# A change to a kernel

A Trainium2 kernel in raw Bass. Each change is traced through the code before it is run; then its result is given, and at the end why.

## The inputs

From the reference program:

~~~python
kernel_name = 'mk_xattn_ffn_d2_seqx_r4_b0ce83'
~~~

The reference program's inputs, by name, type and shape:

~~~text
x: float32 [16, 128, 256]
ctx_768: float32 [16, 128, 192]
L0_xattn_ln1_g: float32 [256]
L0_xattn_ln1_b: float32 [256]
L0_xattn_ln2_g: float32 [192]
L0_xattn_ln2_b: float32 [192]
L0_xattn_Wq: float32 [256, 256]
L0_xattn_bq: float32 [256]
L0_xattn_Wk: float32 [192, 256]
L0_xattn_bk: float32 [256]
L0_xattn_Wv: float32 [192, 256]
L0_xattn_bv: float32 [256]
L0_xattn_Wo: float32 [256, 256]
L0_xattn_bo: float32 [256]
L0_ffn_slot_init: float32 [64, 256]
L0_ffn_slot_scale: float32 [64, 1]
L0_ffn_w1: float32 [128, 512]
L0_ffn_b1: float32 [128]
L0_ffn_w2: float32 [64, 128]
L0_ffn_b2: float32 [64]
L0_ffn_gru_wih: float32 [768, 256]
L0_ffn_gru_whh: float32 [768, 256]
L0_ffn_gru_bih: float32 [768]
L0_ffn_gru_bhh: float32 [768]
L0_ffn_wv: float32 [256, 256]
L0_ffn_bv: float32 [256]
L0_ffn_wo: float32 [256, 256]
L0_ffn_bo: float32 [256]
L0_ffn_tau: float32 [1]
L1_xattn_Wq: float32 [256, 256]
L1_xattn_bq: float32 [256]
L1_xattn_Wk: float32 [192, 256]
L1_xattn_bk: float32 [256]
L1_xattn_Wv: float32 [192, 256]
L1_xattn_bv: float32 [256]
L1_xattn_W1: float32 [256, 512]
L1_xattn_b1: float32 [512]
L1_xattn_W2: float32 [512, 256]
L1_xattn_b2: float32 [256]
L1_ffn_gate_w: float32 [8, 256]
L1_ffn_w13_weight: float32 [8, 1024, 256]
L1_ffn_w2_weight: float32 [8, 256, 512]
~~~

## The kernel

This version passes the check below. Parts that the changes do not touch are left out, as marked.

~~~python
from contextlib import ExitStack
import numpy as np
import concourse.bass as bass
from concourse import mybir
F32 = mybir.dt.float32
ALU = mybir.AluOpType
ACT = mybir.ActivationFunctionType
AXX = mybir.AxisListType.X
P = 128
B, S, D = 16, 128, 256
DC = 192
KD = D // P
GB = 4
GT = GB * S
NG = B // GB
NSLOT, TOPK = 64, 8
NH, HD = 16, 16
HT8 = P // HD
H1 = 2 * D
NE, INTER = 8, 512
NGRP, NPICK = 4, 2
ROW = 268
NT = B * S * NPICK // P + NE - 1
EPS = 1e-5
NEG = -3.0e38
def columns(parts):
    at, out = 0, {}
    for name, n in parts:
        out[name] = (at, n)
        at += n
    return out, at
KEEP, KEEP_N = columns([
# ... lines 33 to 39 left out
KEEP_A = KEEP["w1"][0]
FOLD, FOLD_N = columns([
# ... lines 42 to 44 left out
ROWS, ROWS_N = columns([
    ("bo", D), ("slot_scale", NSLOT), ("b2", NSLOT), ("tau", 1), ("fbo", D), ("abv", D), ("ab2", D),
])
def build(nc, x_d, ctx_d, ctxT_d, keep_d, fold_d, rows_d, experts_d, x3_d, xh_d, sent_d, out_d):
    with ExitStack() as stack:
        def sb(name, shape, dt=F32):
            return stack.enter_context(nc.sbuf_tensor(name, shape, dt))
        def sem(name):
            return stack.enter_context(nc.semaphore(name))
        ps = stack.enter_context(nc.psum_tensor("ps", [P, 8, 512], F32))
        EXP_N = KD * 2 * INTER + INTER // P * D
        experts = sb("experts", [P, NE * EXP_N])
        carve_at = [NE // 2 * EXP_N]
        def carve(n):
            at = carve_at[0]
            carve_at[0] += n
            assert carve_at[0] <= NE * EXP_N
            return experts[:, at:at + n]
# ... lines 63 to 65 left out
        def kept(name, t=1):
            at, n = KEEP[name]
            v = keep[:, at:at + n]
            return v.rearrange("p (t n) -> p t n", t=t) if t > 1 else v
        def fold(name, t=KD):
            at, n = FOLD[name]
            return ring[:, at:at + n].rearrange("p (t n) -> p t n", t=t)
        def row(name):
            at, n = ROWS[name]
            return rows[:, at:at + n]
# ... lines 76 to 82 left out
        w_col = sb("w_col", [P, KD])
        spread = sb("spread", [P, 2 * KD, P])
        slots = sb("slots", [P, KD, NSLOT])
        slot_mean = sb("slot_mean", [P, KD])
        b1_col = sb("b1_col", [P, 1])
# ... lines 88 to 91 left out
        fvo_row = sb("fvo_row", [P, D])
        a, b, c, d, e, f, XT0, X0, XH0 = (carve(1024) for _ in range(9))
        KT, Q1, YT = (carve(1024).rearrange("p (t n) -> p t n", t=KD) for _ in range(3))
        X0, XH0 = (v.rearrange("p (t n) -> p t n", t=GB) for v in (X0, XH0))
        X1, XH3, X4, XH4 = (sb(t, [P, GB, D]) for t in ("X1", "XH3", "X4", "XH4"))
        V1 = sb("V1", [P, GB, 2, D])
        spare_hf = sb("HF", [P, H1 // P * GT])
        spare_ot = sb("OT", [P, KD * GT])
        def split(v, t):
            return v.rearrange("p (t n) -> p t n", t=t)
        HF, OT, xT0 = split(spare_hf[:, :], H1 // P), split(spare_ot[:, :], KD), split(XT0, KD)
        xT1 = sb("xT1", [P, KD, GT])
        C = split(a[:, 0:GB * DC], GB)
        CH, CT, Q, V = split(b, GB), split(c, KD), split(d, KD), split(e, GB)
        PR, PT = split(f[:, 0:512], GB), split(f[:, 512:1024], GB)
        HT = f[:, 0:512]
        LG, LK, EX, MK = (split(a[:, 256 * n:256 * n + 256], GB) for n in range(4))
        AL, RW = split(b[:, 0:256], GB), b[:, 256:512]
        AT = b[:, 512:1024].rearrange("p (h o n) -> p h o n", h=2, o=2)
        GI, NN = split(c[:, 0:512], KD), split(c[:, 512:1024], KD)
        RZ = split(d, 2)
        DF, SN = split(e[:, 0:512], KD), split(e[:, 512:1024], KD)
        SV = split(f[:, 512:1024], 2)
        KB = [split(ring[:, 1024 * n:1024 * n + 1024], HT8) for n in range(2)]
        PP = [split(ring[:, 1024 * n:1024 * n + 1024], HT8) for n in range(2, 4)]
        PQ = [split(ring[:, 1024 * n:1024 * n + 1024], HT8) for n in range(4, 6)]
# ... lines 118 to 122 left out
        mark = sb("mark", [P, 1])
# ... lines 124 to 127 left out
        rc = [sb(f"rc{n}", [P, P]) for n in range(2)]
        gl = sb("gl", [P, B, NE])
        XA = ring[:, 0:B * ROW].rearrange("p (b n) -> p b n", b=B)
# ... lines 131 to 149 left out
        XI = [keep[:, at + ROW * n:at + ROW * (n + 1)] for n in range(2)]
        at += 2 * ROW
        XIT = [keep[:, at + D * n:at + D * n + D].rearrange("p (k n) -> p k n", k=KD) for n in range(2)]
        at += 2 * D
        HA = [keep[:, at + INTER * n:at + INTER * n + INTER] for n in range(2)]
        HAT = [keep[:, at + INTER * n:at + INTER * n + INTER].rearrange("p (k n) -> p k n", k=INTER // P) for n in range(2, 4)]
        YO = [spare_ot[:, D * n:D * n + D] for n in range(2)]
# ... lines 157 to 165 left out
        fold_ps, fold_ok = sem("fold_ps"), sem("fold_ok")
# ... lines 167 to 180 left out
        LAST, UNITS = NG - 1, 2 * GB
        XT_PS, Y_PS = ps[:, 4, 0:D], [ps[:, 5 + u, 0:D] for u in range(2)]
        def tiles_of(eng, step):
            with eng.Fori(0, (NT - 3) // 2) as m:
                step(2 * m + 1, 1, m)
                step(2 * m + 2, 0, m + 1)
        def bank(k):
            return ps[:, k, :]
        def halves(k):
            return ps[:, k:k + 2, :].rearrange("p t (h n) -> p (t h) n", h=2)
        block = stack.enter_context(nc.Block())
        @block.sync
        def _(sp):
            def rows_of(m, first=False):
                if not first:
                    sp.wait_ge(s["x2"], m)
                sp.dma_start(X0, x_g[m]).then_inc(x_in, 16)
                sp.dma_start(C, c_g[m]).then_inc(c_in, 16)
            def context_of(m, first=False):
                if not first:
                    sp.wait_ge(s["v1_ps"], m)
                sp.dma_start(YT, ctxT_d[m]).then_inc(y_in, 16)
            def store(n):
                sp.wait_ge(s["xh4"], n + 1)
                sp.dma_start(x3_g[n], X4[:, :, :]).then_inc(stored, 16)
                sp.dma_start(xh_g[n], XH4[:, :, :]).then_inc(stored, 16)
            rows_of(0, first=True)
# ... lines 208 to 219 left out
            for n in range(NE // 2):
                if n == NE // 2 - 1:
                    sp.wait_ge(s["sc_ps"], UNITS * NG)
                sp.dma_start(experts[:, (NE // 2 + n) * EXP_N:(NE // 2 + n + 1) * EXP_N], experts_d[NE // 2 + n]).then_inc(late_in[n], 16)
            store(LAST)
# ... lines 225 to 229 left out
            def step(t, u, half):
                sp.wait_ge(picked_ok, t + 1)
                sp.wait_ge(xt_ps, t + 1)
                sp.dma_start(XI[u], sent_t[t + 2]).then_inc(xi_in[u], 16)
# ... lines 234 to 239 left out
        def _(pool):
            def root(n, name):
                pool.wait_ge(s["var_" + name], n + 1)
                pool.tensor_tensor(var[name][:, :], var[name][:, :], minus_half[:, :], ALU.pow).then_inc(s["rs_" + name], 1)
            def roots_in(m):
                root(m, "xh")
                pool.memset(CH[:, :, DC:D], 0.0).then_inc(s["ch_pad"], 1)
                root(m, "ch")
            def spread_keys(n, u):
                bb, t = u // 2, u % 2
                if u == 0:
                    pool.wait_ge(s["k"], n + 1)
                if u >= 2:
                    pool.wait_ge(s["sc_ps"], UNITS * n + u - 1)
                pool.tensor_tensor(KB[u % 2], KT[:, t, bb * S:(bb + 1) * S].unsqueeze(1).broadcast_to([P, HT8, S]),
                                   kept("head_mask").unsqueeze(2).broadcast_to([P, HT8, S]), ALU.mult).then_inc(s["kb"], 1)
            def add_bias(n):
                pool.wait_ge(s["xh3"], n + 1)
                pool.tensor_tensor(X1[:, :, :], X1[:, :, :],
                                   row("ab2").unsqueeze(1).broadcast_to([P, GB, D]), ALU.add).then_inc(s["xb"], 1)
            pool.memset(minus_half[:, :], -0.5).then_inc(half_set, 1)
            pool.wait_ge(half_set, 1)
# ... lines 262 to 293 left out
            def add(t, u, half):
                pool.wait_ge(y_ok, t + 3)
                if not isinstance(t, int) or t:
                    pool.wait_ge(added, 16 * t)
                pool.wait_ge(no_ok, t + 1)
                pool.sem_inc(turns, 1)
                pool.indirect_dma_start(out=x3_d, out_offset=bass.IndirectOffsetOnAxis(ap=row_i[u][:, 0:1], axis=0),
                                        in_=YO[u], in_offset=None, compute_op=ALU.add).then_inc(added, 16)
# ... lines 302 to 306 left out
        def _(act):
            def rows_turned(m):
                act.wait_ge(s["xT_ps"], m + 1)
                act.copy(xT0, ps[:, 0:2, :]).then_inc(s["xT"], 1)
            def context_turned(m):
                act.wait_ge(s["cT_ps"], m + 1)
                act.copy(CT[:, 0, :], bank(2))
                act.copy(CT[:, 1, :], bank(0)).then_inc(s["cT"], 1)
            def query(m):
                act.wait_ge(s["q_ps"], m + 1)
                for t in range(KD):
                    ins = act.activation(Q[:, t, :], bank(1 + t), ACT.Identity, bias=q_col[:, t:t + 1], scale=kept("ln2_g")[:, t:t + 1])
                ins.then_inc(s["q"], 1)
            def exp_scores(m):
                act.wait_ge(s["nm"], m + 1)
                for t in range(GB):
                    ins = act.activation(PR[:, t, :], bank(2)[:, t * S:(t + 1) * S], ACT.Exp, bias=nm[:, t:t + 1],
                                         scale=float(D) ** -0.5, accum_out=sm[:, t:t + 1])
                ins.then_inc(s["p"], 1)
            def probs_turned(m):
                act.wait_ge(s["pT_ps"], m + 1)
                act.copy(PT, split(bank(2), GB)).then_inc(s["pT"], 1)
            def rows2_turned(m):
                act.wait_ge(s["xT2_ps"], m + 1)
                act.copy(xT0[:, 0, :], bank(2))
                act.copy(xT0[:, 1, :], bank(0)).then_inc(s["xT2"], 1)
            def hidden(m):
                act.wait_ge(s["h_ps"], m + 1)
                act.activation(HT, bank(1), ACT.Gelu, bias=b1_col[:, 0:1], scale=1.0).then_inc(s["h"], 1)
            def exp_logits(m):
                act.wait_ge(s["top"], m + 1)
                for t in range(GB):
                    ins = act.activation(EX[:, t, :], LG[:, t, :], ACT.Exp, bias=nm[:, t:t + 1], scale=inv_tau[:, 0:1])
                ins.then_inc(s["ex"], 1)
            def shares_turned(m):
                act.wait_ge(s["aT_ps"], m + 1)
                for o in range(2):
                    ins = act.activation(AT[:, :, o, :], bank(0)[:, 0:2 * P].rearrange("p (h n) -> p h n", h=2),
                                         ACT.Copy, scale=kept("half_mask")[:, o:o + 1])
                ins.then_inc(s["aT"], 1)
            def gates(m):
                act.wait_ge(s["rz"], m + 1)
                act.activation(RZ, RZ, ACT.Sigmoid).then_inc(s["rz_act"], 1)
            def candidate(m):
                act.wait_ge(s["n_pre"], m + 1)
                for t in range(KD):
                    ins = act.activation(NN[:, t, :], NN[:, t, :], ACT.Tanh, bias=kept("bih")[:, 4 + t:5 + t], scale=1.0)
                ins.then_inc(s["n_act"], 1)
            def key(n):
                act.wait_ge(s["k_ps"], n + 1)
                for k in range(KD):
                    ins = act.activation(KT[:, k, :], bank(5 + k), ACT.Identity, bias=kept("abk")[:, k:k + 1], scale=1.0)
                ins.then_inc(s["k"], 1)
            def rows3_turned(n):
                act.wait_ge(s["xT3_ps"], n + 1)
                act.copy(xT1[:, :, :], ps[:, 3:5, :]).then_inc(s["xT3"], 1)
            def query1(n):
                act.wait_ge(s["q1_ps"], n + 1)
                for t in range(KD):
                    ins = act.activation(Q1[:, t, :], bank(3 + t), ACT.Identity, bias=kept("abq")[:, t:t + 1], scale=1.0)
                ins.then_inc(s["q1"], 1)
            def exp1(n, u):
                act.wait_ge(s["sub"], UNITS * n + u + 1)
                act.activation(PP[u % 2], PP[u % 2], ACT.Exp, scale=float(HD) ** -0.5).then_inc(s["exp"], 1)
            def probs1_turned(n, u):
                act.wait_ge(s["pt_ps"], UNITS * n + u + 1)
                if u >= 2:
                    act.wait_ge(s["ot_ps"], UNITS * n + u - 1)
                act.copy(PQ[u % 2], ps[:, 5:7, :].rearrange("p t (h n) -> p (t h) n", h=4)).then_inc(s["pt"], 1)
            def hidden1(n):
                act.wait_ge(s["f_ps"], n + 1)
                for m in range(H1 // P):
                    ins = act.activation(HF[:, m, :], bank(3 + m), ACT.Relu, bias=kept("ab1")[:, m:m + 1], scale=1.0)
                ins.then_inc(s["f"], 1)
            def rows4_turned(n):
                act.wait_ge(s["xT4_ps"], n + 1)
                act.copy(xT1[:, :, :], ps[:, 3:5, :]).then_inc(s["xT4"], 1)
            act.wait_ge(keep_in, 16)
            rows_turned(0)
            context_turned(0)
            act.wait_ge(blank_set, 2)
            for h in range(2):
                act.dma_start(x3_d[B * S + h * P // 2:B * S + (h + 1) * P // 2, :], blank[h * P // 2:(h + 1) * P // 2, 0:D]).then_inc(stored, 16)
            act.wait_ge(fold_ok, 2)
            query(0)
            exp_scores(0)
# ... lines 393 to 402 left out
            with act.Fori(0, LAST) as n:
# ... lines 404 to 417 left out
                rows2_turned(n + 1)
                exp1(n, 5)
                probs1_turned(n, 5)
                hidden(n + 1)
                exp1(n, 6)
                probs1_turned(n, 6)
                exp_logits(n + 1)
                exp1(n, 7)
                probs1_turned(n, 7)
                hidden1(n)
                shares_turned(n + 1)
                gates(n + 1)
                candidate(n + 1)
                key(n + 1)
# ... lines 432 to 443 left out
            def turned(t, u):
                act.wait_ge(xt_ps, t + 1)
                act.copy(XIT[u], XT_PS.rearrange("p (k n) -> p k n", k=KD)).then_inc(xt, 1)
            def gate(t, u):
                act.wait_ge(gu_ps, t + 1)
                act.activation(HA[u], ps[:, 2 * u, :], ACT.Silu).then_inc(silu, 1)
            def answer(t, u):
                act.wait_ge(y_ps, t + 1)
                act.wait_ge(turns, t + 1)
                act.copy(YO[u], Y_PS[u]).then_inc(y_ok, 1)
            def step(t, u, half):
                turned(t + 2, u)
                gate(t + 1, 1 - u)
                answer(t - 1, 1 - u)
# ... lines 458 to 467 left out
        def _(pe):
            def mm(out, pairs):
                for k, (w, m) in enumerate(pairs):
                    ins = pe.matmul(out, w, m, start=(k == 0), stop=(k == len(pairs) - 1))
                return ins
            def turn(out, t):
                return pe.transpose(out, t, ident)
            def turn_rows(src, banks):
                for k, o in enumerate(banks):
                    for t in range(GB):
                        ins = turn(bank(o)[:, t * S:(t + 1) * S], src[:, t, k * P:(k + 1) * P])
                return ins
            def turn_x(m):
                pe.wait_ge(s["xh"], m + 1)
                turn_rows(XH0, (0, 1)).then_inc(s["xT_ps"], 1)
            def turn_context(m):
                pe.wait_ge(s["ch"], m + 1)
                pe.wait_ge(s["ch_pad"], m + 1)
                pe.wait_ge(s["xT"], m + 1)
                turn_rows(CH, (2, 0)).then_inc(s["cT_ps"], 1)
            def query(m):
                pe.wait_ge(s["xT"], m + 1)
                pe.wait_ge(s["cT"], m + 1)
                for h in range(KD):
                    ins = mm(bank(1 + h), [(qk[:, k, h * P:(h + 1) * P], xT0[:, k, :]) for k in range(KD)])
                ins.then_inc(s["q_ps"], 1)
            def value(m):
                pe.wait_ge(s["q"], m + 1)
                for t in range(GB):
                    ins = mm(halves(0)[:, t, :], [(CT[:, k, t * S:(t + 1) * S], vo[:, k, :]) for k in range(KD)])
                ins.then_inc(s["v_ps"], 1)
            def score(m):
                pe.wait_ge(s["q"], m + 1)
                for t in range(GB):
                    tok = slice(t * S, (t + 1) * S)
                    ins = mm(bank(2)[:, tok], [(Q[:, k, tok], CT[:, k, tok]) for k in range(KD)])
                ins.then_inc(s["s_ps"], 1)
            def turn_probs(m):
                pe.wait_ge(s["p"], m + 1)
                for t in range(GB):
                    ins = turn(bank(2)[:, t * S:(t + 1) * S], PR[:, t, :])
                ins.then_inc(s["pT_ps"], 1)
            def attend(m):
                pe.wait_ge(s["pT"], m + 1)
                pe.wait_ge(s["v"], m + 1)
                for t in range(GB):
                    ins = mm(halves(0)[:, t, :], [(PT[:, t, :], V[:, t, :])])
                ins.then_inc(s["o_ps"], 1)
            def turn_x2(m):
                pe.wait_ge(s["xh2"], m + 1)
                turn_rows(XH0, (2, 0)).then_inc(s["xT2_ps"], 1)
            def hidden(m):
                pe.wait_ge(s["xT2"], m + 1)
                mm(bank(1), [(w1[:, k, :], xT0[:, k, :]) for k in range(KD)]).then_inc(s["h_ps"], 1)
            def logits(m):
                pe.wait_ge(s["h"], m + 1)
                for t in range(GB):
                    ins = mm(bank(2)[:, t * NSLOT:(t + 1) * NSLOT], [(HT[:, t * S:(t + 1) * S], kept("w2"))])
                ins.then_inc(s["lg_ps"], 1)
            def slot_inputs(m):
                pe.wait_ge(s["al"], m + 1)
                for h in range(2):
                    ins = turn(bank(0)[:, h * P:(h + 1) * P], AL[:, 2 * h:2 * h + 2, :].rearrange("p t n -> p (t n)"))
                ins.then_inc(s["aT_ps"], 1)
                for k in range(KD):
                    for t in range(GB):
                        at = (k * GB + t) * NSLOT
                        mm(bank(1)[:, at:at + NSLOT], [(XH0[:, t, k * P:(k + 1) * P], AL[:, t, :])])
                mm(bank(2)[:, 0:GB * NSLOT], [(ones, AL.rearrange("p t n -> p (t n)"))]).then_inc(s["si_ps"], 1)
            def gates(m):
                pe.wait_ge(s["aT"], m + 1)
                pe.wait_ge(s["gi"], m + 1)
                for g, o in enumerate((0, 2, 1)):
                    for h in range(KD):
                        at = (g * KD + h) * P
                        ins = mm(bank(o)[:, h * 256:(h + 1) * 256], [(kept("wih", KD)[:, k, at:at + P], GI[:, k, :]) for k in range(KD)])
                ins.then_inc(s["gx_ps"], 1)
            def slot_values(m):
                pe.wait_ge(s["sn"], m + 1)
                for h in range(2):
                    ins = mm(bank(0)[:, h * D:(h + 1) * D], [(SN[:, k, h * P:(h + 1) * P], fvo[:, k, :]) for k in range(KD)])
                ins.then_inc(s["sv_ps"], 1)
            def slot_outputs(m):
                pe.wait_ge(s["sv"], m + 1)
                for t in range(GB):
                    ins = mm(halves(1)[:, t, :], [(AT[:, t // 2, t % 2, :], SV[:, t // 2, :])])
                ins.then_inc(s["fo_ps"], 1)
            def key(n):
                pe.wait_ge(y_in, 16 * (n + 1))
                for h in range(KD):
                    ins = mm(bank(5 + h), [(kept("aWk", KD)[:, k, h * P:(h + 1) * P], YT[:, k, :]) for k in range(KD)])
                ins.then_inc(s["k_ps"], 1)
            def turn_x3(n):
                pe.wait_ge(s["xh3"], n + 1)
                turn_rows(XH3, (3, 4)).then_inc(s["xT3_ps"], 1)
            def value1(n):
                pe.wait_ge(s["k"], n + 1)
                for t in range(GB):
                    ins = mm(halves(5)[:, t, :], [(YT[:, k, t * S:(t + 1) * S], kept("aWv", KD)[:, k, :]) for k in range(KD)])
                ins.then_inc(s["v1_ps"], 1)
            def query1(n):
                pe.wait_ge(s["xT3"], n + 1)
                for h in range(KD):
                    ins = mm(bank(3 + h), [(kept("aWq", KD)[:, k, h * P:(h + 1) * P], xT1[:, k, :]) for k in range(KD)])
                ins.then_inc(s["q1_ps"], 1)
            def score1(n, u):
                bb, t = u // 2, u % 2
                pe.wait_ge(s["kb"], UNITS * n + u + 1)
                if u:
                    pe.wait_ge(s["sub"], UNITS * n + u)
                else:
                    pe.wait_ge(s["q1"], n + 1)
                for h in range(2):
                    ins = mm(bank(3 + h), [(Q1[:, t, bb * S:(bb + 1) * S], KB[u % 2][:, 4 * h:4 * h + 4, :].rearrange("p h n -> p (h n)"))])
                ins.then_inc(s["sc_ps"], 1)
            def turn_probs1(n, u):
                pe.wait_ge(s["exp"], UNITS * n + u + 1)
                if u:
                    pe.wait_ge(s["pt"], UNITS * n + u)
                else:
                    pe.wait_ge(s["v1"], n + 1)
                for h in range(HT8):
                    ins = turn(ps[:, 5 + h // 4, h % 4 * S:(h % 4 + 1) * S], PP[u % 2][:, h, :])
                ins.then_inc(s["pt_ps"], 1)
            def attend1(n, u):
                bb, t = u // 2, u % 2
                pe.wait_ge(s["pt"], UNITS * n + u + 1)
                if u:
                    pe.wait_ge(s["ot"], UNITS * n + u)
                for st in range(4):
                    out = ps[32 * st:32 * st + 32, 7, :]
                    mm(out[:, 0:S], [(V1[:, bb, o, 32 * (4 * t + st):32 * (4 * t + st) + 32], PQ[u % 2][:, 2 * st + o, :]) for o in range(2)])
                    ins = mm(out[:, S:2 * S], [(kept("ones_half", 2)[:, o, :], PQ[u % 2][:, 2 * st + o, :]) for o in range(2)])
                ins.then_inc(s["ot_ps"], 1)
            def hidden1(n):
                pe.wait_ge(s["ot"], UNITS * (n + 1))
                for m in range(H1 // P):
                    ins = mm(bank(3 + m), [(kept("aW1", KD)[:, k, m * P:(m + 1) * P], OT[:, k, :]) for k in range(KD)])
                ins.then_inc(s["f_ps"], 1)
            def outputs1(n, half):
                if not half:
                    pe.wait_ge(s["f"], n + 1)
                for t in (2 * half, 2 * half + 1):
                    ins = mm(halves(3)[:, t, :], [(HF[:, k, t * S:(t + 1) * S], kept("aW2", H1 // P)[:, k, :]) for k in range(H1 // P)])
                if half:
                    ins.then_inc(s["y_ps"], 1)
            def turn_x4(n):
                pe.wait_ge(s["xh4"], n + 1)
                turn_rows(XH4, (3, 4)).then_inc(s["xT4_ps"], 1)
            def gate_logits(n):
                pe.wait_ge(s["xT4"], n + 1)
                for t in range(GB):
                    ins = mm(bank(7)[:, t * NE:(t + 1) * NE], [(xT1[:, k, t * S:(t + 1) * S], kept("gate", KD)[:, k, :]) for k in range(KD)])
                ins.then_inc(s["gl_ps"], 1)
# ... lines 622 to 627 left out
            for m in range(KD):
                mm(ps[:, 3, m * D:(m + 1) * D], [(WqT[:, k, m * P:(m + 1) * P], WkT[:, k, :]) for k in range(KD)])
                mm(ps[:, 4, m * D:(m + 1) * D], [(WvT[:, k, m * P:(m + 1) * P], Wo[:, k, :]) for k in range(KD)])
                mm(ps[:, 5, m:m + 1], [(Wq[:, k, m * P:(m + 1) * P], kept("ln1_b")[:, k:k + 1]) for k in range(KD)])
                mm(ps[:, 5, 2 + m:3 + m], [(Wv[:, k, m * P:(m + 1) * P], kept("ln2_b")[:, k:k + 1]) for k in range(KD)])
                ins = mm(ps[:, 6, m * D:(m + 1) * D], [(fold("fwv")[:, k, m * P:(m + 1) * P], fold("fwoT")[:, k, :]) for k in range(KD)])
            ins.then_inc(fold_ps, 1)
            pe.wait_ge(fold_ok, 1)
            for m in range(KD):
                mm(ps[:, 7, m:m + 1], [(WkT[:, k, m * P:(m + 1) * P], u_col[:, k:k + 1]) for k in range(KD)])
            mm(ps[:, 3, 0:D], [(spread[:, k, :], Wo[:, k, :]) for k in range(KD)])
            mm(ps[:, 3, D:2 * D], [(spread[:, 2 + k, :], fold("fwoT")[:, k, :]) for k in range(KD)])
            for m in range(6):
                mm(ps[:, 4, m * NSLOT:(m + 1) * NSLOT], [(fold("whh")[:, k, m * P:(m + 1) * P], slots[:, k, :]) for k in range(KD)])
            pe.wait_ge(keep_in2, 16)
            mm(ps[:, 7, 4:5], [(w1[:, 2 + k, :], slot_mean[:, k:k + 1]) for k in range(KD)]).then_inc(fold_ps, 1)
            pe.wait_ge(fold_ok, 2)
            query(0)
            value(0)
            score(0)
            turn_probs(0)
            attend(0)
            turn_x2(0)
            hidden(0)
            logits(0)
            key(0)
            slot_inputs(0)
            gates(0)
            slot_values(0)
            slot_outputs(0)
            with pe.Fori(0, LAST) as n:
                turn_x3(n)
                value1(n)
                query1(n)
                turn_x(n + 1)
                score1(n, 0)
                turn_context(n + 1)
                query(n + 1)
                score1(n, 1)
                value(n + 1)
                score(n + 1)
                turn_probs1(n, 0)
                score1(n, 2)
# ... lines 671 to 697 left out
                outputs1(n, 0)
                gates(n + 1)
                outputs1(n, 1)
                key(n + 1)
                slot_values(n + 1)
                slot_outputs(n + 1)
                turn_x4(n)
                gate_logits(n)
            turn_x3(LAST)
            value1(LAST)
            query1(LAST)
            score1(LAST, 0)
            for u in range(UNITS):
                if u + 1 < UNITS:
                    score1(LAST, u + 1)
                turn_probs1(LAST, u)
# ... lines 714 to 729 left out
            def turn_in(t, u, half):
                pe.wait_ge(xi_in[u], 16 * (half + 1))
                if not isinstance(t, int) or t:
                    pe.wait_ge(xt, t)
                for k in range(KD):
                    ins = turn(XT_PS[:, k * P:(k + 1) * P], XI[u][:, k * P:(k + 1) * P])
                ins.then_inc(xt_ps, 1)
            def gate_up(t, u):
                at = pe.value_load(e_id[0:1, bass.ds(t, 1)], min_val=0, max_val=NE - 1) * EXP_N
                pe.wait_ge(xt, t + 1)
                for g in range(2):
                    for k in range(KD):
                        ins = pe.matmul(ps[:, 2 * u + g, :], XIT[u][:, k, :], experts[:, bass.ds(at + (2 * k + g) * INTER, INTER)],
                                        start=(k == 0), stop=(k == KD - 1))
                ins.then_inc(gu_ps, 1)
            def turn_act(t, u):
                pe.wait_ge(act_ok, t + 1)
                for k in range(INTER // P):
                    ins = turn(ps[:, 7, k * P:(k + 1) * P], HA[u][:, k * P:(k + 1) * P])
                ins.then_inc(ha_ps, 1)
            def down(t, u):
                at = pe.value_load(e_id[0:1, bass.ds(t, 1)], min_val=0, max_val=NE - 1) * EXP_N
                pe.wait_ge(y_ok, t + 1)
                pe.wait_ge(ha, t + 1)
                for k in range(INTER // P):
                    ins = pe.matmul(Y_PS[u], HAT[u][:, k, :], experts[:, bass.ds(at + 2 * KD * INTER + k * D, D)],
                                    start=(k == 0), stop=(k == INTER // P - 1))
                ins.then_inc(y_ps, 1)
            def step(t, u, half):
                turn_in(t + 2, u, half + 1)
                gate_up(t + 1, 1 - u)
                down(t - 1, 1 - u)
                turn_act(t, u)
# ... lines 763 to 776 left out
        def _(dve):
            settle = dve.drain
            def spread_of(src, width, name, scale=1.0, eps=EPS):
                for t in range(GB):
                    dve.bn_stats(stat[name][:, t, :], src[:, t, 0:width])
                settle()
                for t in range(GB):
                    dve.bn_aggr(mv[name][:, t, :], stat[name][:, t, :])
                settle()
                dve.tensor_scalar(var[name][:, :], mv[name][:, :, 1], scale, eps, ALU.mult, ALU.add).then_inc(s["var_" + name], 1)
            def norm(n, src, out, width, name):
                dve.wait_ge(s["rs_" + name], n + 1)
                for t in range(GB):
                    ins = dve.tensor_scalar(out[:, t, 0:width], src[:, t, 0:width], mv[name][:, t, 0:1], var[name][:, t:t + 1],
                                            ALU.subtract, ALU.mult)
                ins.then_inc(s[name], 1)
            def norm_in(m):
                dve.wait_ge(x_in, 16 * (m + 1))
                spread_of(X0, D, "xh", 1.0 + EPS, EPS * EPS)
                dve.wait_ge(c_in, 16 * (m + 1))
                spread_of(C, DC, "ch")
                norm(m, X0, XH0, D, "xh")
                norm(m, C, CH, DC, "ch")
            def value(m):
                dve.wait_ge(s["v_ps"], m + 1)
                dve.tensor_tensor(V, halves(0), vo_row[:, :].unsqueeze(1).broadcast_to([P, GB, D]), ALU.add).then_inc(s["v"], 1)
            def most(m):
                dve.wait_ge(s["s_ps"], m + 1)
                dve.tensor_reduce(nm[:, :], split(bank(2), GB), AXX, ALU.max)
                settle()
                dve.tensor_scalar(nm[:, :], nm[:, :], -float(D) ** -0.5, None, ALU.mult).then_inc(s["nm"], 1)
            def over_sum(m):
                dve.wait_ge(s["p"], m + 1)
                dve.reciprocal(sm[:, :], sm[:, :])
                settle()
            def add_attention(m):
                dve.wait_ge(s["o_ps"], m + 1)
                for t in range(GB):
                    dve.scalar_tensor_tensor(X0[:, t, :], halves(0)[:, t, :], sm[:, t:t + 1], X0[:, t, :], ALU.mult, ALU.add)
                settle()
                spread_of(X0, D, "xh2")
                norm(m, X0, XH0, D, "xh2")
            def top(m):
                dve.wait_ge(s["lg_ps"], m + 1)
                dve.tensor_tensor(LG, split(bank(2)[:, 0:GB * NSLOT], GB), row("b2").unsqueeze(1).broadcast_to([P, GB, NSLOT]), ALU.add)
                settle()
                for t in range(GB):
                    dve.max(m8[:, t, :], LG[:, t, :])
                settle()
                for t in range(GB):
                    dve.match_replace(LK[:, t, :], m8[:, t, :], LG[:, t, :], NEG)
                dve.tensor_scalar(nm[:, :], m8[:, :, 0], inv_tau[:, 0:1], -1.0, ALU.mult, ALU.mult).then_inc(s["top"], 1)
                settle()
                dve.tensor_tensor(MK, LK, LG, ALU.is_lt)
            def shares(m):
                settle()
                dve.wait_ge(s["ex"], m + 1)
                dve.tensor_tensor(EX, EX, MK, ALU.mult)
                settle()
                dve.tensor_reduce(sm[:, :], EX, AXX, ALU.add)
                settle()
                dve.reciprocal(sm[:, :], sm[:, :])
                settle()
                dve.tensor_tensor(AL, EX, sm[:, :].unsqueeze(2).broadcast_to([P, GB, NSLOT]), ALU.mult).then_inc(s["al"], 1)
            def slot_inputs(m):
                dve.wait_ge(s["si_ps"], m + 1)
                dve.tensor_scalar(RW, bank(2)[:, 0:256], 1e-8, None, ALU.add)
                settle()
                dve.reciprocal(RW, RW)
                settle()
                dve.tensor_tensor(GI, split(bank(1), KD), RW.unsqueeze(1).broadcast_to([P, KD, 256]), ALU.mult).then_inc(s["gi"], 1)
            def per_batch(v):
                return v.rearrange("p (t n) -> p t n", t=GB)
            def for_batches(v):
                return v.unsqueeze(1).broadcast_to([P, GB, NSLOT])
            def gates(m):
                dve.wait_ge(s["gx_ps"], m + 1)
                for g, o in enumerate((0, 2)):
                    for k in range(KD):
                        ins = dve.tensor_tensor(per_batch(RZ[:, g, k * 256:(k + 1) * 256]), per_batch(bank(o)[:, k * 256:(k + 1) * 256]),
                                                for_batches(gh[:, g * KD + k, :]), ALU.add)
                ins.then_inc(s["rz"], 1)
            def candidate(m):
                dve.wait_ge(s["rz_act"], m + 1)
                for k in range(KD):
                    dve.tensor_tensor(per_batch(NN[:, k, :]), per_batch(RZ[:, 0, k * 256:(k + 1) * 256]), for_batches(gh[:, 4 + k, :]), ALU.mult)
                settle()
                dve.tensor_tensor(NN, NN, split(bank(1), KD), ALU.add).then_inc(s["n_pre"], 1)
            def new_slots(m):
                dve.wait_ge(s["n_act"], m + 1)
                for k in range(KD):
                    dve.tensor_tensor(per_batch(DF[:, k, :]), for_batches(slots[:, k, :]), per_batch(NN[:, k, :]), ALU.subtract)
                settle()
                dve.tensor_tensor(DF, DF, split(RZ[:, 1, :], KD), ALU.mult)
                settle()
                dve.tensor_tensor(SN, DF, NN, ALU.add).then_inc(s["sn"], 1)
            def slot_values(m):
                dve.wait_ge(s["sv_ps"], m + 1)
                dve.tensor_tensor(SV, split(bank(0), 2), fvo_row[:, :].unsqueeze(1).broadcast_to([P, 2, D]), ALU.add).then_inc(s["sv"], 1)
            def add_slots(m):
                dve.wait_ge(s["fo_ps"], m + 1)
                dve.tensor_tensor(X1[:, :, :], X0, halves(1), ALU.add).then_inc(s["x2"], 1)
                settle()
                spread_of(X1, D, "xh3")
                norm(m, X1, XH3, D, "xh3")
            def value1(n):
                dve.wait_ge(s["v1_ps"], n + 1)
                dve.wait_ge(v1_zero, 1)
                for t in range(GB):
                    for o in range(2):
                        half = lambda v: v.rearrange("p (h n) -> p h n", n=32)[:, :, o * HD:(o + 1) * HD]
                        ins = dve.tensor_tensor(half(V1[:, t, o, :]), half(halves(5)[:, t, :]), half(row("abv")), ALU.add)
                ins.then_inc(s["v1"], 1)
            def shift(n, u):
                sc = ps[:, 3:5, :].rearrange("p t (h n) -> p (t h) n", h=4)
                dve.wait_ge(s["sc_ps"], UNITS * n + u + 1)
                dve.tensor_reduce(mx[u % 2][:, :], sc, AXX, ALU.max)
                settle()
                if u >= 2:
                    dve.wait_ge(s["pt_ps"], UNITS * n + u - 1)
                dve.tensor_tensor(PP[u % 2], sc, mx[u % 2][:, :].unsqueeze(2).broadcast_to([P, HT8, S]), ALU.subtract).then_inc(s["sub"], 1)
            def divide(n, u):
                bb, t = u // 2, u % 2
                dve.wait_ge(s["ot_ps"], UNITS * n + u + 1)
                dve.reciprocal(rc[u % 2][:, :], ps[:, 7, S:2 * S])
                settle()
                dve.tensor_tensor(OT[:, t, bb * S:(bb + 1) * S], ps[:, 7, 0:S], rc[u % 2][:, :], ALU.mult).then_inc(s["ot"], 1)
            def add_outputs(n):
                dve.wait_ge(s["xb"], n + 1)
                dve.wait_ge(stored, 32 * (n + 1))
                dve.wait_ge(s["y_ps"], n + 1)
                dve.tensor_tensor(X4[:, :, :], X1[:, :, :], halves(3), ALU.add)
                settle()
                spread_of(X4, D, "xh4")
            def gate_logits(n):
                dve.wait_ge(s["gl_ps"], n + 1)
                dve.tensor_copy(gl[:, bass.ds(n * GB, GB), :], split(bank(7)[:, 0:GB * NE], GB)).then_inc(s["gl"], 1)
            norm_in(0)
            dve.wait_ge(rows_in, 16)
            dve.wait_ge(fold_in, 16)
# ... lines 917 to 929 left out
            dve.tensor_scalar(slot_mean[:, :], slot_mean[:, :], 1.0 / NSLOT, None, ALU.mult)
            dve.wait_ge(fold_ps, 1)
            for m in range(KD):
                dve.tensor_scalar(qk[:, m, :], ps[:, 3, m * D:(m + 1) * D], kept("ln1_g")[:, m:m + 1], None, ALU.mult)
# ... lines 934 to 938 left out
            for k in range(KD):
                dve.tensor_scalar(spread[:, k, :], ones, w_col[:, k:k + 1], None, ALU.mult)
                dve.tensor_scalar(spread[:, 2 + k, :], ones, kept("fbv")[:, k:k + 1], None, ALU.mult)
            settle()
            dve.tensor_copy(mark[:, :], w_col[:, 0:1]).then_inc(fold_ok, 1)
            dve.wait_ge(fold_ps, 2)
            dve.tensor_tensor(q_col[:, :], ps[:, 7, 0:KD], kept("ln2_g"), ALU.mult)
            dve.tensor_tensor(b1_col[:, :], ps[:, 7, 4:5], kept("b1"), ALU.add)
            dve.tensor_tensor(vo_row[:, :], ps[:, 3, 0:D], row("bo"), ALU.add)
            dve.tensor_tensor(fvo_row[:, :], ps[:, 3, D:2 * D], row("fbo"), ALU.add)
            dve.tensor_tensor(gh[:, :, :], ps[:, 4, 0:6 * NSLOT].rearrange("p (m n) -> p m n", m=6),
                              b_rz[:, :].unsqueeze(2).broadcast_to([P, 6, NSLOT]), ALU.add)
            settle()
            dve.tensor_copy(mark[:, :], w_col[:, 0:1]).then_inc(fold_ok, 1)
            value(0)
            most(0)
            over_sum(0)
            add_attention(0)
            top(0)
            shares(0)
            slot_inputs(0)
            gates(0)
            candidate(0)
            new_slots(0)
            slot_values(0)
            add_slots(0)
            with dve.Fori(0, LAST) as n:
                norm_in(n + 1)
                value1(n)
                shift(n, 0)
                shift(n, 1)
                value(n + 1)
                most(n + 1)
                shift(n, 2)
                divide(n, 0)
                over_sum(n + 1)
                shift(n, 3)
                divide(n, 1)
                add_attention(n + 1)
                shift(n, 4)
                divide(n, 2)
                shift(n, 5)
                divide(n, 3)
                shift(n, 6)
                divide(n, 4)
                top(n + 1)
                shift(n, 7)
                divide(n, 5)
                shares(n + 1)
                divide(n, 6)
                divide(n, 7)
                slot_inputs(n + 1)
                gates(n + 1)
                candidate(n + 1)
                new_slots(n + 1)
                add_outputs(n)
                slot_values(n + 1)
                norm(n, X4, XH4, D, "xh4")
                add_slots(n + 1)
                gate_logits(n)
            value1(LAST)
            for u in range(UNITS):
                shift(LAST, u)
                if u >= 2:
                    divide(LAST, u - 2)
            divide(LAST, UNITS - 2)
            divide(LAST, UNITS - 1)
            add_outputs(LAST)
            norm(LAST, X4, XH4, D, "xh4")
            gate_logits(LAST)
            settle()
            def over(v, n):
                return v.unsqueeze(2).broadcast_to([P, B, n])
            def ranks(v, n, before, out):
                one, two_ = (t[:, 0:B * n * n].rearrange("p (b e o) -> p b e o", b=B, e=n) for t in (cmp1, cmp2))
                other, own = v.unsqueeze(2).broadcast_to([P, B, n, n]), v.unsqueeze(3).broadcast_to([P, B, n, n])
                dve.tensor_tensor(one, other, own, ALU.is_gt)
                dve.tensor_tensor(two_, other, own, ALU.is_equal)
                settle()
                dve.tensor_tensor(two_, two_, kept(before, n).unsqueeze(1).broadcast_to([P, B, n, n]), ALU.mult)
                settle()
                dve.tensor_tensor(one, one, two_, ALU.add)
                settle()
                dve.tensor_reduce(out, one, AXX, ALU.add)
                settle()
# ... lines 1024 to 1098 left out
            def pick(t, u, half):
                dve.wait_ge(xi_in[u], 16 * (half + 1))
                dve.tensor_tensor(row_w8[u][:, :], tile_hot[:, bass.ds(t, 1), :].rearrange("p t e -> p (t e)"), XI[u][:, D + 1:D + 1 + NE], ALU.mult)
                dve.tensor_copy(row_no[:, bass.ds(t, 1)], XI[u][:, D:D + 1])
                settle()
                dve.tensor_reduce(row_w[u][:, :], row_w8[u][:, :], AXX, ALU.add).then_inc(picked_ok, 1)
            def gated(t, u):
                dve.wait_ge(silu, t + 1)
                dve.wait_ge(picked_ok, t + 1)
                dve.scalar_tensor_tensor(HA[u], HA[u], row_w[u][:, 0:1], ps[:, 2 * u + 1, :], ALU.mult, ALU.mult).then_inc(act_ok, 1)
            def turned(t, u):
                dve.wait_ge(ha_ps, t + 1)
                dve.tensor_copy(HAT[u], ps[:, 7, :].rearrange("p (k n) -> p k n", k=INTER // P)).then_inc(ha, 1)
            def number(t, u):
                dve.wait_ge(turns, t + 1)
                dve.tensor_copy(row_i[u][:, :], row_no[:, bass.ds(t, 1)]).then_inc(no_ok, 1)
            def step(t, u, half):
                pick(t + 2, u, half + 1)
                gated(t + 1, 1 - u)
                turned(t, u)
                number(t - 1, 1 - u)
# ... lines 1120 to 1131 left out
def packed(parts, width, arrays):
    out = np.zeros((P, width), np.float32)
    for name, (at, n) in parts.items():
        out[:, at:at + n] = np.reshape(arrays[name], (P, n))
    return out
def tiles(w):
    k = -(-w.shape[0] // P)
    full = np.zeros((k * P, w.shape[1]), w.dtype)
    full[:w.shape[0]] = w
    return full.reshape(k, P, w.shape[1]).transpose(1, 0, 2)
def wide(w, n):
    full = np.zeros((w.shape[0], n), w.dtype)
    full[:, :w.shape[1]] = w
    return full
def kernel(**inputs):
# ... lines 1147 to 1154 left out
    keep = packed(KEEP, KEEP_N, {
# ... lines 1156 to 1158 left out
        "w1": tiles(Fn("w1").T), "w2": Fn("w2").T, "wih": tiles(Fn("gru_wih").T),
# ... lines 1160 to 1162 left out
        "before_group": np.tile(np.tril(np.ones((NGRP, NGRP), np.float32), -1).reshape(1, -1), (P, 1)),
        "before_expert": np.tile(np.tril(np.ones((NE, NE), np.float32), -1).reshape(1, -1), (P, 1)),
        "tile_start": np.tile(P * np.arange(B, dtype=np.float32), (P, 1)), "tile_no": np.tile(np.arange(NT, dtype=np.float32), (P, 1)),
        "expert_no": np.tile(np.arange(NE, dtype=np.float32), (P, 1)),
# ... lines 1167 to 1171 left out
    fold = packed(FOLD, FOLD_N, {
        "WqT": tiles(A("Wq").T), "WkT": tiles(wide(A("Wk").T, D)), "Wq": tiles(A("Wq")), "Wo": tiles(A("Wo")),
        "WvT": tiles(wide(A("Wv").T, D)), "Wv": tiles(A("Wv")), "whh": tiles(Fn("gru_whh").T),
        "fwv": tiles(Fn("wv")), "fwoT": tiles(Fn("wo").T), "slots": tiles(Fn("slot_init").T),
    })
# ... lines 1177 to 1189 left out
    for name, a in arrays.items():
        a = np.ascontiguousarray(a)
        feed["in_" + name] = a
        args.append(nc.dram_tensor("in_" + name, a.shape, mybir.dt.from_np(a.dtype), kind="ExternalInput").ap())
    out = nc.dram_tensor("out_x", (B, S, D), F32, kind="ExternalOutput").ap()
    scratch = [nc.dram_tensor(name, shape, F32, kind="Internal").ap()
# ... lines 1196 to 1200 left out
~~~

## The check

Each version is built for the chip and then run in the instruction-level simulator with its race detector on. The run must end, and the outputs must be finite and agree with the reference within bounds. A version can fail by a data race, a semaphore race, a deadlock, NaN or inf, wrong values, a read of memory that it has not written, or a refusal by the build. The simulator fills memory that was never written with NaN and refuses most reads of bytes that still belong to an earlier tile.

## Change 1, to the kernel above

~~~diff
--- before.py
+++ after.py
@@ -186,6 +186,8 @@
                 step(2 * m + 2, 0, m + 1)
         def bank(k):
             return ps[:, k, :]
+        def attend_bank(u):
+            return 7 if u < UNITS - 1 else 3
         def halves(k):
             return ps[:, k:k + 2, :].rearrange("p t (h n) -> p (t h) n", h=2)
         block = stack.enter_context(nc.Block())
@@ -311,7 +313,7 @@
             def context_turned(m):
                 act.wait_ge(s["cT_ps"], m + 1)
                 act.copy(CT[:, 0, :], bank(2))
-                act.copy(CT[:, 1, :], bank(0)).then_inc(s["cT"], 1)
+                act.copy(CT[:, 1, :], bank(7)).then_inc(s["cT"], 1)
             def query(m):
                 act.wait_ge(s["q_ps"], m + 1)
                 for t in range(KD):
@@ -421,8 +423,8 @@
                 hidden(n + 1)
                 exp1(n, 6)
                 probs1_turned(n, 6)
+                exp1(n, 7)
                 exp_logits(n + 1)
-                exp1(n, 7)
                 probs1_turned(n, 7)
                 hidden1(n)
                 shares_turned(n + 1)
@@ -483,8 +485,7 @@
             def turn_context(m):
                 pe.wait_ge(s["ch"], m + 1)
                 pe.wait_ge(s["ch_pad"], m + 1)
-                pe.wait_ge(s["xT"], m + 1)
-                turn_rows(CH, (2, 0)).then_inc(s["cT_ps"], 1)
+                turn_rows(CH, (2, 7)).then_inc(s["cT_ps"], 1)
             def query(m):
                 pe.wait_ge(s["xT"], m + 1)
                 pe.wait_ge(s["cT"], m + 1)
@@ -592,10 +593,10 @@
             def attend1(n, u):
                 bb, t = u // 2, u % 2
                 pe.wait_ge(s["pt"], UNITS * n + u + 1)
-                if u:
+                if 0 < u < UNITS - 1:
                     pe.wait_ge(s["ot"], UNITS * n + u)
                 for st in range(4):
-                    out = ps[32 * st:32 * st + 32, 7, :]
+                    out = ps[32 * st:32 * st + 32, attend_bank(u), :]
                     mm(out[:, 0:S], [(V1[:, bb, o, 32 * (4 * t + st):32 * (4 * t + st) + 32], PQ[u % 2][:, 2 * st + o, :]) for o in range(2)])
                     ins = mm(out[:, S:2 * S], [(kept("ones_half", 2)[:, o, :], PQ[u % 2][:, 2 * st + o, :]) for o in range(2)])
                 ins.then_inc(s["ot_ps"], 1)
@@ -633,16 +634,16 @@
                 ins = mm(ps[:, 6, m * D:(m + 1) * D], [(fold("fwv")[:, k, m * P:(m + 1) * P], fold("fwoT")[:, k, :]) for k in range(KD)])
             ins.then_inc(fold_ps, 1)
             pe.wait_ge(fold_ok, 1)
+            pe.wait_ge(s["cT"], 1)
             for m in range(KD):
                 mm(ps[:, 7, m:m + 1], [(WkT[:, k, m * P:(m + 1) * P], u_col[:, k:k + 1]) for k in range(KD)])
-            mm(ps[:, 3, 0:D], [(spread[:, k, :], Wo[:, k, :]) for k in range(KD)])
-            mm(ps[:, 3, D:2 * D], [(spread[:, 2 + k, :], fold("fwoT")[:, k, :]) for k in range(KD)])
+            mm(ps[:, 3, 0:D], [(spread[:, k, :], Wo[:, k, :]) for k in range(KD)]).then_inc(fold_ps, 1)
+            query(0)
+            mm(ps[:, 5, 0:D], [(spread[:, 2 + k, :], fold("fwoT")[:, k, :]) for k in range(KD)])
             for m in range(6):
                 mm(ps[:, 4, m * NSLOT:(m + 1) * NSLOT], [(fold("whh")[:, k, m * P:(m + 1) * P], slots[:, k, :]) for k in range(KD)])
             pe.wait_ge(keep_in2, 16)
-            mm(ps[:, 7, 4:5], [(w1[:, 2 + k, :], slot_mean[:, k:k + 1]) for k in range(KD)]).then_inc(fold_ps, 1)
-            pe.wait_ge(fold_ok, 2)
-            query(0)
+            mm(ps[:, 6, 0:1], [(w1[:, 2 + k, :], slot_mean[:, k:k + 1]) for k in range(KD)]).then_inc(fold_ps, 1)
             value(0)
             score(0)
             turn_probs(0)
@@ -655,13 +656,13 @@
             gates(0)
             slot_values(0)
             slot_outputs(0)
+            value1(0)
             with pe.Fori(0, LAST) as n:
                 turn_x3(n)
-                value1(n)
                 query1(n)
                 turn_x(n + 1)
+                turn_context(n + 1)
                 score1(n, 0)
-                turn_context(n + 1)
                 query(n + 1)
                 score1(n, 1)
                 value(n + 1)
@@ -701,10 +702,10 @@
                 key(n + 1)
                 slot_values(n + 1)
                 slot_outputs(n + 1)
+                value1(n + 1)
                 turn_x4(n)
                 gate_logits(n)
             turn_x3(LAST)
-            value1(LAST)
             query1(LAST)
             score1(LAST, 0)
             for u in range(UNITS):
@@ -815,7 +816,6 @@
                     dve.scalar_tensor_tensor(X0[:, t, :], halves(0)[:, t, :], sm[:, t:t + 1], X0[:, t, :], ALU.mult, ALU.add)
                 settle()
                 spread_of(X0, D, "xh2")
-                norm(m, X0, XH0, D, "xh2")
             def top(m):
                 dve.wait_ge(s["lg_ps"], m + 1)
                 dve.tensor_tensor(LG, split(bank(2)[:, 0:GB * NSLOT], GB), row("b2").unsqueeze(1).broadcast_to([P, GB, NSLOT]), ALU.add)
@@ -876,9 +876,6 @@
             def add_slots(m):
                 dve.wait_ge(s["fo_ps"], m + 1)
                 dve.tensor_tensor(X1[:, :, :], X0, halves(1), ALU.add).then_inc(s["x2"], 1)
-                settle()
-                spread_of(X1, D, "xh3")
-                norm(m, X1, XH3, D, "xh3")
             def value1(n):
                 dve.wait_ge(s["v1_ps"], n + 1)
                 dve.wait_ge(v1_zero, 1)
@@ -898,16 +895,15 @@
             def divide(n, u):
                 bb, t = u // 2, u % 2
                 dve.wait_ge(s["ot_ps"], UNITS * n + u + 1)
-                dve.reciprocal(rc[u % 2][:, :], ps[:, 7, S:2 * S])
-                settle()
-                dve.tensor_tensor(OT[:, t, bb * S:(bb + 1) * S], ps[:, 7, 0:S], rc[u % 2][:, :], ALU.mult).then_inc(s["ot"], 1)
+                o = attend_bank(u)
+                dve.reciprocal(rc[u % 2][:, :], bank(o)[:, S:2 * S])
+                settle()
+                dve.tensor_tensor(OT[:, t, bb * S:(bb + 1) * S], bank(o)[:, 0:S], rc[u % 2][:, :], ALU.mult).then_inc(s["ot"], 1)
             def add_outputs(n):
                 dve.wait_ge(s["xb"], n + 1)
                 dve.wait_ge(stored, 32 * (n + 1))
                 dve.wait_ge(s["y_ps"], n + 1)
                 dve.tensor_tensor(X4[:, :, :], X1[:, :, :], halves(3), ALU.add)
-                settle()
-                spread_of(X4, D, "xh4")
             def gate_logits(n):
                 dve.wait_ge(s["gl_ps"], n + 1)
                 dve.tensor_copy(gl[:, bass.ds(n * GB, GB), :], split(bank(7)[:, 0:GB * NE], GB)).then_inc(s["gl"], 1)
@@ -943,17 +939,20 @@
             dve.tensor_copy(mark[:, :], w_col[:, 0:1]).then_inc(fold_ok, 1)
             dve.wait_ge(fold_ps, 2)
             dve.tensor_tensor(q_col[:, :], ps[:, 7, 0:KD], kept("ln2_g"), ALU.mult)
-            dve.tensor_tensor(b1_col[:, :], ps[:, 7, 4:5], kept("b1"), ALU.add)
             dve.tensor_tensor(vo_row[:, :], ps[:, 3, 0:D], row("bo"), ALU.add)
-            dve.tensor_tensor(fvo_row[:, :], ps[:, 3, D:2 * D], row("fbo"), ALU.add)
+            settle()
+            dve.tensor_copy(mark[:, :], w_col[:, 0:1]).then_inc(fold_ok, 1)
+            dve.wait_ge(fold_ps, 3)
+            dve.tensor_tensor(b1_col[:, :], ps[:, 6, 0:1], kept("b1"), ALU.add)
+            dve.tensor_tensor(fvo_row[:, :], ps[:, 5, 0:D], row("fbo"), ALU.add)
             dve.tensor_tensor(gh[:, :, :], ps[:, 4, 0:6 * NSLOT].rearrange("p (m n) -> p m n", m=6),
                               b_rz[:, :].unsqueeze(2).broadcast_to([P, 6, NSLOT]), ALU.add)
             settle()
-            dve.tensor_copy(mark[:, :], w_col[:, 0:1]).then_inc(fold_ok, 1)
             value(0)
             most(0)
             over_sum(0)
             add_attention(0)
+            norm(0, X0, XH0, D, "xh2")
             top(0)
             shares(0)
             slot_inputs(0)
@@ -962,6 +961,9 @@
             new_slots(0)
             slot_values(0)
             add_slots(0)
+            settle()
+            spread_of(X1, D, "xh3")
+            norm(0, X1, XH3, D, "xh3")
             with dve.Fori(0, LAST) as n:
                 norm_in(n + 1)
                 value1(n)
@@ -974,18 +976,19 @@
                 over_sum(n + 1)
                 shift(n, 3)
                 divide(n, 1)
+                shift(n, 4)
                 add_attention(n + 1)
-                shift(n, 4)
                 divide(n, 2)
                 shift(n, 5)
+                norm(n + 1, X0, XH0, D, "xh2")
                 divide(n, 3)
                 shift(n, 6)
                 divide(n, 4)
+                shift(n, 7)
                 top(n + 1)
-                shift(n, 7)
                 divide(n, 5)
+                divide(n, 6)
                 shares(n + 1)
-                divide(n, 6)
                 divide(n, 7)
                 slot_inputs(n + 1)
                 gates(n + 1)
@@ -993,8 +996,13 @@
                 new_slots(n + 1)
                 add_outputs(n)
                 slot_values(n + 1)
+                settle()
+                spread_of(X4, D, "xh4")
+                add_slots(n + 1)
                 norm(n, X4, XH4, D, "xh4")
-                add_slots(n + 1)
+                settle()
+                spread_of(X1, D, "xh3")
+                norm(n + 1, X1, XH3, D, "xh3")
                 gate_logits(n)
             value1(LAST)
             for u in range(UNITS):
@@ -1004,6 +1012,8 @@
             divide(LAST, UNITS - 2)
             divide(LAST, UNITS - 1)
             add_outputs(LAST)
+            settle()
+            spread_of(X4, D, "xh4")
             norm(LAST, X4, XH4, D, "xh4")
             gate_logits(LAST)
             settle()
~~~

### Trace

1. The diff in order.
- `attend_bank(u)`: bank 7 for u 0 to 6, bank 3 for u = 7.
- ACT `context_turned` reads bank 7 instead of 0.
- ACT `exp1(n, 7)` goes before `exp_logits(n + 1)`.
- PE `turn_context` targets (2, 7) and loses its `xT` wait.
- PE `attend1` uses `attend_bank`; u = 7 has no `ot` wait.
- PE prologue: new `cT` wait, three `fold_ps` increments, `query(0)` earlier, outputs moved to banks 5 and 6, `fold_ok` 2 wait removed.
- PE `value1` moves to the previous iteration's end; `turn_context` precedes `score1(n, 0)`.
- DVE: `norm` and `spread_of` leave `add_attention`, `add_slots` and `add_outputs` for the callers; `divide` follows the bank; the fold is split at `fold_ps` 2 and 3; shifts 4 and 7 and divide 6 move earlier.

2. Bank 7 under `turn_context`. At m = 0 it is the first printed use. The fold then writes `ps[:, 7, m:m + 1]`; could ACT still be reading bank 7? `pe.wait_ge(s["cT"], 1)` precedes it, and the increment sits on the bank 7 copy. At m = n+1 the previous reader is DVE `gate_logits(n-1)`. PE waits `ch` >= n+2, made by `norm_in(n + 1)`, which follows that copy on the FIFO DVE queue. For n = 0 the earlier reader is the `q_col` line, also before it. Bank 2 was read last by `add_slots(n)`, again before `norm_in(n + 1)`. The lost `xT` wait protected bank 0, which is no longer written there; `query` keeps its own `xT` wait for bank 1.

3. Does `attend1(n, 0)` overwrite bank 7 before ACT copied it? It has no `ot` wait, but PE `query(n + 1)` waits `cT` >= n+2 and comes earlier on PE. In the last group, `turn_probs1(LAST, 0)` waits `v1` = 4, set by DVE after `gate_logits(LAST-1)`. Ordered in both cases.

4. Bank 3 at u = 7. `score1(n, 7)` filled banks 3 and 4. `shift(n, 7)` reads them and raises `sub` to 8n+8; `exp1` waits that, and `pt` 8n+8 follows it on ACT. `attend1(n, 7)` waits `pt` 8n+8, so DVE's read is over. `divide(n, 7)` reads bank 3 through the same helper. `hidden1` writes bank 3 only after `ot` >= 8(n+1). `attend1(n, 6)` still waits divide 5 for bank 7, and `divide(n, 6)` may overlap the u = 7 matmuls, in a different bank. Both column groups in a bank are complete before the next start flag, so clearing the written bits, as the Trainium skill's page "PSUM — Partial Sum Buffer" describes, loses nothing.

5. Prologue. `fold_ps` reaches 1, then 2 at the `ps[:, 3, 0:D]` matmul, then 3 at `ps[:, 6, 0:1]`. DVE waits 1, 2, 3. The bank 7 columns read for `q_col` are earlier on PE, where matmuls complete in order. Next, PE writes banks 1, 2, 5, 4 and 6 while DVE reads 3 and 7: disjoint. Banks 4, 5 and 6 held stage 1 results; their reads are in lines 934 to 938, which are left out. No printed stage 2 line reads those results, and `fold_ok` 1 follows a settle. `query(0)` needs `qk`, begun after `fold_ps` 1 and settled before `fold_ok` 1, which PE waits.

6. What did the removed `fold_ok` 2 wait cover? `q_col`: ACT still waits it before `query(0)`. `b1_col`: ACT `hidden(0)` waits `h_ps`, which comes through `xT2` and `xh2`, after DVE wrote it. `fvo_row`, `gh` and `vo_row` are consumed by DVE, with a settle before `value(0)`. PE's overwrite of banks 5 and 6 in `key(0)` comes after `turn_probs(0)`, which waits `p`; that needs `nm`, after the DVE reads. Counts: `fold_ok` still ends at 2.

7. `value1` early. At the end of iteration n, `value1(n + 1)` waits `k` >= n+2, so ACT has read banks 5 and 6. DVE reads the result in the next iteration. Between them come `turn_x4` (3, 4), `gate_logits` (7), `turn_x3`, `query1` and `score1` (3, 4) and, inside the loop, `turn_x`, `turn_context`, `query`, `value` and `score` (0, 1, 2, 7). `turn_probs1(n + 1, 0)` is the next writer of 5 and 6 and waits `v1`. `context_of` reloads YT on `v1_ps` >= m, when both readers of the old YT are done. Trips: `value1(0)` before the loop, 1 to 3 inside, no repeat at LAST; total 4. ACT `key(n + 1)` follows `candidate(n + 1)`, whose result PE already needed for `slot_values(n + 1)`. No cycle arises.

8. Statistics split. `spread_of` reads X4 after the new settle. `add_slots(n + 1)` overwrites X1 after `add_outputs(n)` read it with the bias included. `norm` of X4 uses its own named `mv` and `var`. A settle precedes `spread_of(X1)`, so the new X1 has landed. `x2` is incremented by the X1 instruction, the last printed reader of X0. The order of variance increments at the tail remains xh4 then xh3, matching any Pool order that worked before. The prologue and LAST copies each have settle, spread and norm.

9. Could the xh2 move deadlock? DVE now runs `shift(n, 4)` before `add_attention(n + 1)`, and `shift(n, 5)` before the xh2 `norm`. Shift 4 needs `kb` for u = 4: Pool must do `spread_keys(n, 4)` before waiting `var_xh2`. Shift 5 needs `score1(n, 5)` ahead of PE `turn_x2(n + 1)`. Those orders are in left-out lines 262 to 293 and 671 to 697. Printed ACT has `rows2_turned(n + 1)` immediately before `exp1(n, 5)`, compatible with score 5 having been issued. Nothing printed makes a cycle.

10. Tail of the units. DVE: shift 7, `top`, divides 5 and 6, `shares`. ACT: exp 7, `exp_logits`, probs 7. Exp 7 needs shift 7, now before `top`; `exp_logits` needs `top`. Divide 6 needs `attend1(n, 6)`, which needs probs 6 and divide 5, both earlier. A PE `slot_inputs(n + 1)` ahead of that attend would block it; its place is left out, but ACT's `shares_turned(n + 1)` comes after `hidden1(n)`, suggesting the later place. `shares` begins with a settle, so MK is safe.

11. Weighing: every visible new bank use has an ordering line. The riskiest new access is the u = 7 write to bank 3, closed by `pe.wait_ge(s["pt"], UNITS * n + u + 1)`. The remaining risk is a wait cycle through the left-out Pool and PE orders. The forecast is a pass.

Verdict before the run: it passes the check (chance of passing: 77 in 100).

### Result

The version passed the check.

## Why change 1 passed

A near version failed with a data race:

~~~text
RaceCondition: Single-core race (core 0)
READ(X4) without proper synchronization with prior op WRITE(X4) which is DVE instruction #235, but this READ is only synchronized with DVE instructions through #234.
Prior Instruction I-2499 : DVE TensorTensor wait:S[s_y_ps]>=R[DVE_tmp_2316] out=[dt.float32@X4_set:[[1024, 128], [1, 1024]]] in=[dt.float32@X1_set:[[1024, 128], [1, 1024]], dt.float32@ps_set+1536:[[4096, 128], [1, 1024]]] op=AluOpType.add 
Current Instruction I-2502 : DVE BNStats out=[dt.float32@stat_xh4_set:[[24, 128], [1, 6]]] in=[dt.float32@X4_set:[[1024, 128], [1, 256]]] 
~~~

From that version to this one:

~~~diff
--- before.py
+++ after.py
@@ -997,7 +997,9 @@
                 add_outputs(n)
                 slot_values(n + 1)
+                settle()
                 spread_of(X4, D, "xh4")
                 add_slots(n + 1)
                 norm(n, X4, XH4, D, "xh4")
+                settle()
                 spread_of(X1, D, "xh3")
                 norm(n + 1, X1, XH3, D, "xh3")
~~~

The place most easily broken is the split of `add_outputs`: its `settle()` and `spread_of(X4, D, "xh4")` moved to the callers, so each caller must restore a drain or a covering wait between the X4 write and `bn_stats`. The loop does so with `settle()` after `slot_values(n + 1)`; the copy after `add_outputs(LAST)` has its own. In the earlier kernel the `settle()` inside `add_outputs` protected this pair.

The near version lacks that loop line. Its message names the pair: the X4 TensorTensor (I-2499, DVE #235) and BNStats I-2502, ordered only through #234. `slot_values(n + 1)` stands between them, but its wait on `sv_ps` covers PE work, not the X4 write.

The deciding rule, from the message, is that DVE issue order does not order a read after a DVE write. The Trainium skill's page "VectorE: DVE Perf Modes" likewise denies that the automatic per-op DRAIN makes such a read safe, yet it measured one intervening DVE op as removing the stale read. One intervenes here, so message and measurement differ, and chip harm in the near version is not shown.

The second added `settle()` keeps `spread_of(X1, D, "xh3")` behind `add_slots(n + 1)`; its absence alone was not run.

The bank changes in the loop hold through `ch`, `cT`, `v1`, `pt` and `ot` waits in the printed code; those in the fold rest on `fold_ps`, `fold_ok`, the `cT` wait and, for the overwrite in `key(0)`, the `nm` and `p` waits, with some of the reads in left-out lines 934 to 938.

The trace in hindsight. The forecast was right. Step 8 decided it: X4 statistics "after the new settle" and a settle before X1, the two lines the near version lacks. Step 1 is false in one place: "`norm` and `spread_of` leave `add_attention`"; only `norm` leaves, and `spread_of(X0, D, "xh2")` stays. Its grouping also takes a `norm` from `add_outputs`, which had none. The recounted totals hold: `fold_ps` to 3, `fold_ok` to 2, four `value1` groups, `v1` = 4 at LAST. Steps 5, 9 and 10 rested partly on left-out lines (934 to 938, the Pool order, the PE order); the pass settles for the simulator that they hide no race or wait cycle.

To carry over. When a write and its statistics pass are split out of a VectorE helper, check at every caller that a drain, or a semaphore wait that covers the write, still stands between them; an unrelated instruction in between does not satisfy the checker.
